# A change to a kernel

A Trainium2 kernel in raw Bass. Each change is traced through the code before it is run; then its result is given, and at the end why.

## The inputs

From the reference program:

~~~python
kernel_name = 'mk_audio_tower_d1_tok_audfeat512_r4_236433'
~~~

The reference program's inputs, by name, type and shape:

~~~text
x: float32 [16, 64, 750]
L0_tok_w1: float32 [202, 808]
L0_tok_b1: float32 [808]
L0_tok_w2: float32 [808, 128]
L0_tok_b2: float32 [128]
L0_attn_W_qkv: float32 [128, 1536]
L0_attn_W_out: float32 [512, 128]
L0_attn_b_out: float32 [128]
L0_ffn_Wr: float32 [128, 8]
L0_ffn_W1: float32 [8, 128, 512]
L0_ffn_b1: float32 [8, 512]
L0_ffn_W2: float32 [8, 512, 128]
L0_ffn_b2: float32 [8, 128]
~~~

## The kernel

This version passes the check below. Parts that the changes do not touch are left out, as marked.

~~~python
import math
from contextlib import ExitStack
import numpy as np
import concourse.bass as bass
from concourse import mybir
ds = bass.ds
class Tally:
    def __init__(self, sem):
        self.sem, self.base, self.k = sem, 0, 0
    def up(self, n=1):
        self.k += n
        return self.base + self.k
    def now(self):
        return self.base + self.k
    def enter(self, i, start, per):
        self.start, self.per, self.outer = start, per, self.base + self.k
        self.base, self.k = self.outer + (i - start) * per, 0
    def leave(self, trips):
        assert self.k == self.per, (self.k, self.per)
        self.base, self.k = self.outer + trips * self.per, 0
class Counts:
    def __init__(self, sems):
        self.t = {n: Tally(s) for n, s in sems.items()}
    def up(self, name, n=1):
        return self.t[name].up(n)
    def job(self, s):
        return s, self.t[f"slot{s}"].up()
    def enter(self, i, start, per):
        self.loop = per
        for n, k in per.items():
            self.t[n].enter(i, start, k)
    def leave(self, trips):
        for n in self.loop:
            self.t[n].leave(trips)
PLAN = [("turn", 0), ("turn", 1), ("out", 1), ("score", 4), ("mix", 0), ("relu", 2), ("score", 5), ("mix", 1),
        ("relu", 3), ("emb", 0),
        ("turn", 2), ("turn", 3), ("score", 6), ("mix", 2), ("score", 7), ("mix", 3), ("hid", 0), ("col2", 0),
        ("col1", 0), ("relu", 4), ("qk", 0), ("qk", 1), ("relu", 5), ("qk", 2), ("qk", 3), ("v", 0), ("v", 1),
        ("turn", 4), ("turn", 5), ("next", 0), ("mix", 4), ("next", 1), ("relu", 6), ("mix", 5), ("logit", 0),
        ("out", 0), ("relu", 7), ("hid", 1),
        ("turn", 6), ("turn", 7), ("next", 2), ("mix", 6), ("next", 3), ("mix", 7), ("relu next", 0),
        ("hid", 2), ("relu next", 1), ("hid", 3)]
NO_JOB = ("mix", "relu", "relu next")
BEFORE = ("emb", "col1", "qk", "v", "next", "relu next")
AFTER = (("out", 1), ("col2", 0), ("logit", 0))
START = [("first", 0), ("first", 1), ("first", 2), ("first", 3), ("emb", 0), ("col1", 0), ("qk", 0), ("qk", 1),
         ("qk", 2), ("qk", 3), ("next", 0), ("next", 1), ("v", 0), ("v", 1), ("next", 2), ("next", 3),
         ("hid", 0), ("hid", 1), ("relu next", 0), ("hid", 2), ("relu next", 1), ("hid", 3)]
END = [("out", 1), ("col2", 0), ("logit", 0)]
STEPS = [("residual", 1), ("second norm", 0), ("largest", 2), ("thresholds", 2), ("embeddings", 0), ("settle", 2),
         ("first norm", 0), ("largest", 3), ("thresholds", 3), ("settle", 3), ("largest", 0), ("logits", 0),
         ("thresholds", 0), ("residual", 0), ("settle", 0), ("largest", 1), ("thresholds", 1), ("settle", 1)]
STEPS_BEFORE = ("embeddings", "first norm") + tuple((s, d) for s in ("largest", "thresholds", "settle") for d in (0, 1))
STEPS_AFTER = (("residual", 1), "second norm", "logits")
def steps(first, last):
    skip = (STEPS_AFTER if first else ()) + (STEPS_BEFORE if last else ())
    return [(step, n) for step, n in STEPS if step not in skip and (step, n) not in skip]
def walk(c, plan, skip=()):
    at = 0
    for kind, n in plan:
        job = None
        if kind not in NO_JOB:
            if kind not in skip and (kind, n) not in skip:
                job = c.job(at % 3)
            at += 1
        elif kind == "mix" and n % 4 == 0:
            c.heads = c.job(3)
        if kind not in skip and (kind, n) not in skip:
            yield kind, n, job
def per_round(rounds):
    n = {f"slot{s}": 0 for s in range(4)}
    at = 0
    for kind, k in PLAN:
        if kind not in NO_JOB:
            n[f"slot{at % 3}"] += rounds
            at += 1
        elif kind == "mix" and k % 4 == 0:
            n["slot3"] += rounds
    return n
def audio_tower(nc, x, tok_w1, tok_b1, tok_w2, tok_b2, w_qkv, w_out, b_out, w_r, e_w1, e_b1, e_w2, e_b2,
                cos_c, sin_c, out):
    f32, bf16, i32 = mybir.dt.float32, mybir.dt.bfloat16, mybir.dt.int32
    ALU, ACT, AX = mybir.AluOpType, mybir.ActivationFunctionType, mybir.AxisListType
    RMAX, RADD = bass.bass_isa.ReduceOp.max, bass.bass_isa.ReduceOp.add
    P = 128
    B, CH, T = x.shape
    PATCH = 200
    S = -(-T // PATCH)
    BINS = PATCH // 2 + 1
    HALF = PATCH // 2
    HID = tok_w1.shape[1]
    D = tok_w2.shape[1]
    MT = 7
    MW = -(-HID // MT)
    MS = [min(MW, HID - MW * m) for m in range(MT)]
    ROWS = B * CH
    PARTS = ROWS * S // 1024
    XT = ROWS // P
    NTOK = ROWS * S
    NT = NTOK // P
    G = NTOK // 512
    SEQ = NTOK // B
    HEADS, DH = 8, 64
    INNER = HEADS * DH
    E = w_r.shape[1]
    F = e_w1.shape[2]
    CAP = min(1024, NTOK)
    CT = CAP // P
    EPS = 1e-5
    TINY = 1e-36
    SIGN, PI_BITS = -2147483648, 0x40490FDB
    LOWEST = -3.0e38
    rows2 = nc.dram_tensor("rows2", (NTOK, D), f32, kind="Internal").ap()
    ctx = ExitStack()
    with ctx:
        def sb(name, shape, dt=f32):
            return ctx.enter_context(nc.sbuf_tensor(name, shape, dt))
        def carve(name, words):
            area = sb(name, [P, words])
            def stage():
                at = [0]
                def cut(shape, dt=f32):
                    n = math.prod(shape[1:]) * (1 if dt != bf16 else 0.5)
                    lo = at[0]
                    at[0] += int(n)
                    assert at[0] <= words, (name, at[0])
                    v = area[0:shape[0], lo:at[0]]
                    if dt != f32:
                        v = v.bitcast(dt)
                    if len(shape) == 2:
                        return v
                    if len(shape) == 3:
                        return v.rearrange("p (a b) -> p a b", b=shape[2])
                    return v.rearrange("p (a b c) -> p a b c", b=shape[2], c=shape[3])
                return cut
            return stage
        front = carve("front", 23552)
        back = carve("back", 3 * NTOK)
        cut = front()
        x_cur = cut([P, 2, S * PATCH])
        even = cut([P, 2 * S, BINS])
        odd = cut([P, 2 * S, HALF - 1])
        even_t = cut([BINS, 1024])
        odd_t = cut([HALF - 1, 1024])
        re = [cut([BINS, 1024]) for i in range(2)]
        im = [cut([BINS, 1024]) for i in range(2)]
        pi_im = cut([BINS, 1024])
        re_sq = cut([BINS, 1024])
        im_sq = cut([BINS, 1024])
        mag_sq = cut([BINS, 1024])
        den = cut([BINS, 1024])
        cosb = cut([BINS, BINS])
        sinb = cut([HALF - 1, BINS])
        cut = back()
        f_mag = cut([BINS, NTOK])
        f_ang = cut([BINS, NTOK])
        f_cor = cut([BINS, NTOK])
        w1m = sb("w1m", [BINS, HID])
        w1a = sb("w1a", [BINS, HID])
        b1c = sb("b1c", [MW, MT])
        w2t = sb("w2t", [MW, MT, D])
        b2b = sb("b2b", [P, D])
        bob = sb("bob", [P, D])
        wqkv = sb("wqkv", [P, 3 * INNER])
        wo = sb("wo", [P, INNER // P, D])
        wr = sb("wr", [P, E])
        h = sb("h", [P, NT, D])
        hid = sb("hid", [MW, MT, 512])
        stats = sb("stats", [P, 4, 6])
        mv = sb("mv", [P, 4, 2])
        var_eps = sb("var_eps", [P, 4])
        rstd = sb("rstd", [P, 4])
        zero = sb("zero", [P, 1])
        minus_half = sb("minus_half", [P, 4])
        xn = sb("xn", [P, 4, D])
        xn2 = sb("xn2", [P, 4, D])
        cut = front()
        qk = [cut([P, 8, 512]) for i in range(2)]
        v_sb = [cut([P, 4, INNER]) for i in range(2)]
        NS = 4
# ... lines 181 to 184 left out
        cut = back()
        cut([P, 2 * NTOK])
        sc2 = cut([P, 8, SEQ])
        x2_t = cut([P, 512])
        emb = sb("emb", [P, 512])
        xcur = sb("xcur", [P, 512])
        top = sb("top", [P, 8, 16])
# ... lines 192 to 209 left out
        BITS = 30
# ... lines 211 to 216 left out
        not_before = sb("not_before", [P, P])
        cut = front()
        pr = cut([P, E, NT])
        seg32 = cut([P, E, NT])
# ... lines 221 to 241 left out
        cut = back()
# ... lines 243 to 252 left out
        ps = [ctx.enter_context(nc.psum_tensor(f"ps{i}", [P, 1024], f32)) for i in range(4)]
        names = ["slot0", "slot1", "slot2", "slot3",
                 "full0", "full1", "full2", "full3",
                 "free0", "free1", "free2", "free3",
                 "x_in", "zero_ok", "basis_in", "tok_w_in", "att_w_in", "const", "fold", "fold_used", "re_ok", "im_ok", "sq_ok", "msq_ok",
                 "mag_ok", "den_ok", "ratio_ok", "atan_ok", "feat_ok", "ve_ok", "rstd_ok", "xn_ok",
                 "xn2_ok", "relu_ok", "tau_ok", "more_ok", "pool_held", "held", "anymore_ok", "rows_out",
                 "mx_in", "mx_ok", "ex_in", "ex_ok", "sm_in", "sm_ok", "pr_ok", "round_ok", "rest_ok", "vals_ok", "cnt_in", "rk_in", "hot_ok",
                 "slots_ok", "ew_in0", "ew_in1", "xg_in0", "xg_in1", "xg_used", "y_ok", "y_out", "y_free", "ew_used"]
        sems = {n: None if n.startswith("slot") and n[4:].isdigit() else ctx.enter_context(nc.semaphore(n))
# ... lines 263 to 279 left out
        def _(sp):
# ... lines 281 to 284 left out
            with sp.Fori(0, NTOK // 1024) as i:
                sp.wait_ge(sems["fold_used"], i + 1)
                sp.dma_start(x_cur[:, :, 0:T], xr[ds(i * (2 * P), 2 * P), :].rearrange("(t p) n -> p t n", p=P))\
                    .then_inc(sems["x_in"], 16)
            sp.dma_start(w1m[:, :], tok_w1[0:BINS, :]).then_inc(sems["tok_w_in"], 16)
            sp.dma_start(w1a[:, :], tok_w1[BINS:2 * BINS, :]).then_inc(sems["tok_w_in"], 16)
            for m in range(MT):
                sp.dma_start(w2t[0:MS[m], m, :], tok_w2[m * MW:m * MW + MS[m], :]).then_inc(sems["tok_w_in"], 16)
                sp.dma_start(b1c[0:MS[m], m:m + 1], tok_b1[m * MW:m * MW + MS[m]].rearrange("(p a) -> p a", a=1))\
                    .then_inc(sems["tok_w_in"], 16)
            sp.dma_start(b2b[:, :], tok_b2.partition_broadcast(P)).then_inc(sems["tok_w_in"], 16)
            sp.dma_start(bob[:, :], b_out.partition_broadcast(P)).then_inc(sems["tok_w_in"], 16)
            sp.dma_start(wqkv[:, :], w_qkv).then_inc(sems["att_w_in"], 16)
            sp.dma_start(wo[:, :, :], w_out.rearrange("(k p) d -> p k d", p=P)).then_inc(sems["att_w_in"], 16)
# ... lines 299 to 321 left out
        def _(g):
# ... lines 323 to 339 left out
            g.engine_nop().then_inc(sems["const"], 1)
            def power():
                g.wait_ge(sems["ve_ok"], c.up("ve_ok"))
                g.tensor_tensor(rstd[:, :], var_eps[:, :], minus_half[:, :], ALU.pow)\
                    .then_inc(sems["rstd_ok"], 1)
            def anymore(d):
                g.wait_ge(sems["more_ok"], c.up("more_ok"))
                g.sem_inc(sems["pool_held"], 1)
                g.partition_all_reduce(more_all[:, d % 2, :], more[:, d % 2, :], P, RMAX)\
                    .then_inc(sems["anymore_ok"], 1)
            def attention_round(first=False, last=False):
                for step, n in steps(first, last):
                    if step in ("first norm", "second norm"):
                        power()
                    elif step == "thresholds":
                        anymore(n)
            def squares(i):
                g.wait_ge(sems["re_ok"], i + 1)
                if i:
                    g.wait_ge(sems["msq_ok"], i)
                g.tensor_tensor(re_sq[:, :], re[i % 2][:, :], re[i % 2][:, :], ALU.mult)
                g.wait_ge(sems["im_ok"], i + 1)
                g.tensor_tensor(im_sq[:, :], im[i % 2][:, :], im[i % 2][:, :], ALU.mult)
                g.drain()
                g.engine_nop().then_inc(sems["sq_ok"], 1)
            squares(0)
            for i in range(PARTS):
                if i + 1 < PARTS:
                    squares(i + 1)
                g.wait_ge(sems["den_ok"], i + 1)
                g.tensor_tensor(f_ang[:, i * 1024:(i + 1) * 1024], im[i % 2][:, :], den[:, :], ALU.mult)\
                    .then_inc(sems["ratio_ok"], 1)
            power()
            anymore(0)
            anymore(1)
            attention_round(first=True)
            with g.Fori(0, G // 2 - 2) as r:
                c.enter(r, 0, {"ve_ok": 4, "more_ok": 8})
                for _ in range(2):
                    attention_round()
                c.leave(G // 2 - 2)
            for _ in range(2):
                attention_round()
            attention_round(last=True)
            power()
            g.wait_ge(sems["mx_in"], 1)
            g.partition_all_reduce(c8[1][:, :], c8[0][:, :], P, RMAX).then_inc(sems["mx_ok"], 1)
            g.wait_ge(sems["sm_in"], 1)
            g.partition_all_reduce(c8[3][:, :], c8[2][:, :], P, RADD).then_inc(sems["sm_ok"], 1)
            g.wait_ge(sems["ex_ok"], 1)
            g.tensor_copy(vals[:, :, :, 0], iota_r[:, 0:NT].unsqueeze(1).to_broadcast([P, E, NT]))
            g.tensor_copy(vals[:, :, :, 1], iota_p[:, :].unsqueeze(1).to_broadcast([P, E, NT]))
            g.wait_ge(sems["round_ok"], 1)
            g.tensor_tensor(rest[:, :, :], pr[:, :, :], vals[:, :, :, 2], ALU.subtract).then_inc(sems["rest_ok"], 1)
            g.wait_ge(sems["round_ok"], 2)
            g.tensor_tensor(vals[:, :, :, 4], rest[:, :, :], vals[:, :, :, 3], ALU.subtract)
# ... lines 396 to 399 left out
            def gather(e, p):
                g.wait_ge(sems["slots_ok"], e + 1)
                g.wait_ge(sems["xg_used"], e + 1)
                g.sem_inc(sems["pool_held"], 1)
                for s in range(CT):
                    g.indirect_dma_start(xg[p][:, s, :], None, rows2[:, :],
                                         bass.IndirectOffsetOnAxis(ap=gather_at[p][:, s:s + 1], axis=0))\
                        .then_inc(sems[f"xg_in{p}"], 16)
            def scatter(e, p, first=False):
                g.wait_ge(sems["y_ok"], e + 1)
                if not first:
                    g.wait_ge(sems["y_out"], e * (16 * CT))
                g.sem_inc(sems["y_free"], 1)
                for s in range(CT):
                    g.indirect_dma_start(orow[:, :], bass.IndirectOffsetOnAxis(ap=add_at[p][:, s:s + 1], axis=0),
                                         y[p][:, s, :], None, compute_op=ALU.add)\
                        .then_inc(sems["y_out"], 16)
# ... lines 417 to 419 left out
            gather(2, 0)
            scatter(0, 0, first=True)
            with g.Fori(0, (E - 4) // 2) as n:
                for p in range(2):
# ... lines 424 to 430 left out
        def _(a):
            c = Counts(sems)
            a.dma_start(cosb[:, :], cos_c).then_inc(sems["basis_in"], 16)
            a.dma_start(sinb[:, :], sin_c).then_inc(sems["basis_in"], 16)
            def filled(job):
                a.wait_ge(sems[f"full{job[0]}"], job[1])
            def empty(job, dst, cols, func=ACT.Copy, **kw):
                filled(job)
                s = job[0]
                a.activation(dst, ps[s][:, 0:cols], func, **kw).then_inc(sems[f"free{s}"], 1)
            def columns(i):
                for s, (k, dst) in enumerate(((BINS, even_t), (HALF - 1, odd_t))):
                    filled(c.job(s))
                    for t in range(2):
                        last = a.activation(
                            dst[:, t * 512:(t + 1) * 512].rearrange("k (r s) -> k s r", s=S),
                            ps[s][0:k, t * 512:(t + 1) * 512].rearrange("k (s r) -> k s r", s=S), ACT.Copy)
                    last.then_inc(sems[f"free{s}"], 1)
            def real_imaginary(i):
                if i > 1:
                    a.wait_ge(sems["ratio_ok"], i - 1)
                filled(c.job(2))
                a.activation(re[i % 2][:, :], ps[2][0:BINS, :], ACT.Copy).then_inc(sems["free2"], 1)
                a.drain().then_inc(sems["re_ok"], 1)
                filled(c.job(3))
                a.activation(im[i % 2][:, :], ps[3][0:BINS, :], ACT.Identity, bias=zero[0:BINS, :])\
                    .then_inc(sems["free3"], 1)
                a.drain().then_inc(sems["im_ok"], 1)
            def half_phase(groups):
                for t in groups:
                    a.wait_ge(sems["ratio_ok"], t // 2 + 1)
                    a.activation(f_ang[:, t * 512:(t + 1) * 512], f_ang[:, t * 512:(t + 1) * 512], ACT.Arctan)\
                        .then_inc(sems["atan_ok"], 1)
            a.wait_ge(sems["zero_ok"], 1)
            columns(0)
            real_imaginary(0)
            for i in range(PARTS):
                if i + 1 < PARTS:
                    columns(i + 1)
                a.wait_ge(sems["msq_ok"], i + 1)
                a.activation(f_mag[:, i * 1024:(i + 1) * 1024], mag_sq[:, :], ACT.Sqrt).then_inc(sems["mag_ok"], 1)
                if i + 1 < PARTS:
                    real_imaginary(i + 1)
            half_phase(range(2))
            a.wait_ge(sems["tok_w_in"], 16 * (4 + 2 * MT))
            def attention_round(t, p, plan=PLAN, skip=()):
                for kind, n, job in walk(c, plan, skip):
                    if kind in ("first", "hid"):
                        filled(job)
                        for m in range(2 * n, min(2 * n + 2, MT)):
                            last = a.activation(hid[0:MS[m], m, :], ps[job[0]][0:MS[m], m % 2 * 512:(m % 2 + 1) * 512],
                                                ACT.Gelu, bias=b1c[0:MS[m], m:m + 1])
                        last.then_inc(sems[f"free{job[0]}"], 1)
                    elif kind == "emb":
                        empty(job, emb[:, :], 512)
                        if type(t) is int and t < 0:
                            half_phase(range(2, G))
                    elif kind == "col1":
                        empty(job, xcur[:, :], 512)
                    elif kind == "col2":
                        empty(job, x2_t[:, :], 512)
                    elif kind == "qk":
                        empty(job, qk[1 - p][:, 2 * n:2 * n + 2, :].rearrange("p a n -> p (a n)"), 1024,
                              scale=DH ** -0.5 if n < 2 else 1.0)
                    elif kind == "v":
                        empty(job, v_sb[1 - p][:, 2 * n:2 * n + 2, :].rearrange("p a n -> p (a n)"), 1024)
                    elif kind in ("score", "next"):
                        empty(job, sc[n % NS][:, :, :].rearrange("p a n -> p (a n)"), 1024)
                    elif kind in ("relu", "relu next"):
                        a.wait_ge(sems["tau_ok"], (t + 1 if kind == "relu next" else t) * 4 + (n // 2 + 1))
                        for r in range(4):
                            a.activation(prob[n % NS][:, r, :], sc[n % NS][:, r, :], ACT.Relu,
                                         bias=minus_tau[:, n // 2 % 2, n % 2 * 4 + r:n % 2 * 4 + r + 1])
                        a.drain().then_inc(sems["relu_ok"], 1)
                    elif kind == "turn":
                        empty(job, prob_t[n % 2][:, :, :].rearrange("p a n -> p (a n)"), 1024)
                    elif kind == "mix" and n % 4 == 3:
                        empty(c.heads, o_t[:, :, :].rearrange("p a n -> p (a n)"), 1024)
            attention_round(-1, 1, START)
            attention_round(0, 0, skip=AFTER)
            with a.Fori(0, G // 2 - 2) as r:
# ... lines 512 to 515 left out
            attention_round(G - 3, 1)
            attention_round(G - 2, 0, skip=("hid",))
            attention_round(G - 1, 1, skip=("hid",) + BEFORE)
            attention_round(G, 0, END)
            a.wait_ge(sems["ex_in"], 1)
# ... lines 521 to 528 left out
            def expert_columns():
                empty(c.job(2), xg_t[:, :], 1024)
            def expert_gelus(n, p):
                a.wait_ge(sems[f"ew_in{p}"], (n + 1) * 64)
                for m in range(F // P):
                    empty(c.job(m % 2), eh[:, m, :], 1024, ACT.Gelu, bias=eb1[p][:, m:m + 1])
# ... lines 535 to 547 left out
        def _(t_):
            c = Counts(sems)
            mm = nc.tensor.matmul
            def slot(job):
                c.hidden.pop(job[0], None)
                t_.wait_ge(sems[f"free{job[0]}"], job[1])
                return ps[job[0]]
            def emptied(job):
                t_.wait_ge(sems[f"free{job[0]}"], job[1] + 1)
            def done(job, ins):
                ins.then_inc(sems[f"full{job[0]}"], 1)
# ... lines 559 to 561 left out
            with t_.Fori(0, NTOK // 1024) as i:
                c.enter(i, 0, {"fold": 2} | {f"slot{s}": 1 for s in range(4)})
                jobs = [c.job(s) for s in range(4)]
                for s, (src, k) in enumerate(((even, BINS), (odd, HALF - 1))):
                    t_.wait_ge(sems["fold"], c.up("fold"))
                    o = slot(jobs[s])
                    for q in range(2 * S):
                        last = nc.tensor.transpose(o[0:k, q * P:(q + 1) * P], src[:, q, :], ident[:, :])
                    done(jobs[s], last)
                t_.wait_ge(sems["basis_in"], 32)
                for s, basis, cols in ((2, cosb, even_t), (3, sinb, odd_t)):
                    emptied(jobs[s - 2])
                    o = slot(jobs[s])
                    for q in range(2):
                        last = mm(o[0:BINS, q * 512:(q + 1) * 512], basis[:, :], cols[:, q * 512:(q + 1) * 512],
                                  start=True, stop=True)
                    done(jobs[s], last)
                c.leave(NTOK // 1024)
            def attention_round(t, p, plan=PLAN, skip=()):
                c.hidden = {s: (s, c.t[f"slot{s}"].now()) for s in range(3)}
                qkv, turned, heads = [], {}, {1: (3, c.t["slot3"].now())}
                for kind, n, job in walk(c, plan, skip):
                    if kind in ("first", "hid"):
                        g = t + 1 if kind == "first" else t + 2
                        if n == 0:
                            t_.wait_ge(sems["feat_ok"], g + 1)
                        o = slot(job)
                        if kind == "first":
                            c.hidden[job[0]] = job
                        for m in range(2 * n, min(2 * n + 2, MT)):
                            for w, f in ((w1m, f_mag), (w1a, f_ang)):
                                last = mm(o[0:MS[m], m % 2 * 512:(m % 2 + 1) * 512], w[:, m * MW:m * MW + MS[m]],
                                          f[:, ds(g * 512, 512)], start=(w is w1m), stop=(w is w1a))
                        done(job, last)
                    elif kind == "emb":
                        o = slot(job)
                        for gelu in c.hidden.values():
                            emptied(gelu)
                        for j in range(4):
                            for m in range(MT):
                                last = mm(o[:, j * D:(j + 1) * D], hid[0:MS[m], m, j * P:(j + 1) * P],
                                          w2t[0:MS[m], m, :], start=(m == 0), stop=(m == MT - 1))
                        done(job, last)
                    elif kind in ("col1", "col2"):
                        src, ok, g = (xn, "xn_ok", t + 2) if kind == "col1" else (xn2, "xn2_ok", t)
                        t_.wait_ge(sems[ok], g)
                        o = slot(job)
                        for j in range(4):
                            last = nc.tensor.transpose(o[:, j * P:(j + 1) * P], src[:, j, :], ident[:, :])
                        done(job, last)
                        if kind == "col1":
                            columns = job
                        else:
                            columns2 = job
                    elif kind == "qk":
                        if n == 0:
                            emptied(columns)
                        o = slot(job)
                        for q in range(2):
# ... lines 621 to 624 left out
                        qkv.append(job)
                    elif kind == "v":
                        o = slot(job)
                        for q in range(2):
# ... lines 629 to 631 left out
                        qkv.append(job)
                    elif kind in ("score", "next"):
                        b, hp = divmod(n, 4)
                        z = qk[1 - p if kind == "next" else p]
                        o = slot(job)
                        if kind == "next" and n == 0:
                            for g in {g[0]: g for g in qkv if g[0] != job[0]}.values():
                                emptied(g)
# ... lines 640 to 645 left out
                        done(job, last)
                    elif kind == "turn":
                        t_.wait_ge(sems["relu_ok"], t * 8 + (n + 1))
                        o = slot(job)
# ... lines 650 to 656 left out
                        turned[n] = job
                    elif kind == "mix":
                        b, hp = divmod(n, 4)
                        if hp == 0:
# ... lines 661 to 671 left out
                        if hp == 3:
                            done(c.heads, last)
                    elif kind == "out":
                        emptied(heads[n])
                        o = slot(job)
# ... lines 677 to 680 left out
                        done(job, last)
                    elif kind == "logit":
                        emptied(columns2)
                        o = slot(job)
# ... lines 685 to 687 left out
                        done(job, last)
            t_.wait_ge(sems["tok_w_in"], 16 * (4 + 2 * MT))
            t_.wait_ge(sems["att_w_in"], 48)
            attention_round(-1, 1, START)
            attention_round(0, 0, skip=AFTER)
            with t_.Fori(0, G // 2 - 2) as r:
# ... lines 694 to 697 left out
            attention_round(G - 3, 1)
            attention_round(G - 2, 0, skip=("hid",))
            attention_round(G - 1, 1, skip=("hid",) + BEFORE)
            attention_round(G, 0, END)
            def total(n, ins, cols):
                t_.wait_ge(sems["cnt_in"], n + 1)
                job = c.job(0)
                done(job, mm(slot(job)[:, 0:cols], ones[:, :], ins, start=True, stop=True))
# ... lines 706 to 717 left out
            def expert_slots(e):
                t_.wait_ge(sems["hot_ok"], e + 1)
                job = c.job(3)
                o = slot(job)
                for j in range(NT):
                    last = mm(o[:, 0:5 * CT], lo_hot[:, j, :], hi_val[:, j, :, :].rearrange("p v s -> p (v s)"),
                              start=(j == 0), stop=(j == NT - 1))
                done(job, last)
            def expert_columns(n, p):
                t_.wait_ge(sems[f"xg_in{p}"], (n + 1) * (16 * CT))
                job = c.job(2)
                o = slot(job)
                for s in range(CT):
                    last = nc.tensor.transpose(o[:, s * P:(s + 1) * P], xg[p][:, s, :], ident[:, :])
                done(job, last)
                return job
            def expert_hidden(n, p):
                t_.wait_ge(sems[f"ew_in{p}"], (n + 1) * 64)
                emptied((2, c.t["slot2"].now()))
                t_.sem_inc(sems["xg_used"], 1)
                jobs = []
                for m in range(F // P):
                    jobs.append(c.job(m % 2))
                    o = slot(jobs[-1])
                    for q in range(CAP // 512):
                        last = mm(o[:, q * 512:(q + 1) * 512], ew1[p][:, m * P:(m + 1) * P],
                                  xg_t[:, q * 512:(q + 1) * 512], start=True, stop=True)
                    done(jobs[-1], last)
                return jobs
            def expert_out(p, hidden):
                for job in hidden:
                    emptied(job)
                job = c.job(3)
                o = slot(job)
                for s in range(CT):
                    for k in range(F // P):
                        last = mm(o[:, s * D:(s + 1) * D], eh[:, k, s * P:(s + 1) * P], ew2[p][:, k, :],
                                  start=(k == 0), stop=(k == F // P - 1))
                done(job, last)
# ... lines 757 to 772 left out
        def _(v):
            c = Counts(sems)
            def filled(job):
                v.wait_ge(sems[f"full{job[0]}"], job[1])
                return ps[job[0]]
            def emptied(job):
                v.wait_ge(sems[f"free{job[0]}"], job[1] + 1)
            def free(job, ins):
                ins.then_inc(sems[f"free{job[0]}"], 1)
# ... lines 782 to 786 left out
            v.drain().then_inc(sems["zero_ok"], 1)
            def fold(i):
                xv = x_cur[:, :, :].rearrange("p t (s n) -> p (t s) n", n=PATCH)
                if i:
                    for s in range(2):
                        v.wait_ge(sems[f"full{s}"], i)
                v.wait_ge(sems["x_in"], (i + 1) * 16)
                v.tensor_copy(even[:, :, 0:BINS:HALF], xv[:, :, 0:BINS:HALF])
                v.tensor_tensor(even[:, :, 1:HALF], xv[:, :, 1:HALF], xv[:, :, PATCH - 1:HALF:-1], ALU.add)\
                    .then_inc(sems["fold"], 1)
                v.tensor_tensor(odd[:, :, :], xv[:, :, 1:HALF], xv[:, :, PATCH - 1:HALF:-1], ALU.subtract)\
                    .then_inc(sems["fold"], 1)
                v.drain().then_inc(sems["fold_used"], 1)
            def features(groups):
                for t in groups:
                    v.wait_ge(sems["atan_ok"], t + 1)
                    fa = f_ang[:, t * 512:(t + 1) * 512]
                    v.scalar_tensor_tensor(fa, fa, 2.0, f_cor[:, t * 512:(t + 1) * 512], ALU.mult, ALU.add)\
                        .then_inc(sems["feat_ok"], 1)
            def phases(i):
                part = slice(i * 1024, (i + 1) * 1024)
                r, m = re[i % 2], im[i % 2]
                for s in range(4):
                    c.job(s)
                v.wait_ge(sems["im_ok"], i + 1)
                v.tensor_scalar(pi_im[:, :].bitcast(i32), m[:, :].bitcast(i32), SIGN, PI_BITS,
                                ALU.bitwise_and, ALU.bitwise_or)
                v.drain()
                v.wait_ge(sems["re_ok"], i + 1)
                v.scalar_tensor_tensor(f_cor[:, part], r[:, :], 0.0, pi_im[:, :], ALU.is_lt, ALU.mult)
                v.wait_ge(sems["sq_ok"], i + 1)
                v.scalar_tensor_tensor(mag_sq[:, :], re_sq[:, :], TINY, im_sq[:, :], ALU.add, ALU.add)\
                    .then_inc(sems["msq_ok"], 1)
                if i + 2 < PARTS:
                    fold(i + 2)
                v.wait_ge(sems["mag_ok"], i + 1)
                if i:
                    v.wait_ge(sems["ratio_ok"], i)
                v.scalar_tensor_tensor(den[:, :].bitcast(i32), r[:, :].bitcast(i32), SIGN,
                                       f_mag[:, part].bitcast(i32), ALU.bitwise_and, ALU.bitwise_or)
                v.drain()
                v.tensor_tensor(den[:, :], den[:, :], r[:, :], ALU.add)
                if i + 1 == PARTS:
                    features(range(1))
                v.drain()
                v.reciprocal(den[:, :], den[:, :]).then_inc(sems["den_ok"], 1)
            fold(0)
            fold(1)
            for i in range(PARTS):
                phases(i)
            features(range(1, 2))
            v.wait_ge(sems["tok_w_in"], 16 * (4 + 2 * MT))
            def largest(d, jobs):
                for u in range(2):
                    emptied(jobs[u])
                v.sem_inc(sems["held"], 1)
                v.drain()
                for r in range(8):
                    v.max(top[:, r, 0:8], sc[(2 * d + r // 4) % NS][:, r % 4, :])
            def thresholds(d):
                q = d % 2
                v.drain()
                for r in range(8):
                    v.match_replace(sc2[:, r, :], top[:, r, 0:8], sc[(2 * d + r // 4) % NS][:, r % 4, :], LOWEST)
                v.drain()
                for r in range(8):
                    v.max(top[:, r, 8:16], sc2[:, r, :])
                v.drain()
                v.tensor_tensor_scan(csum[:, :, :].rearrange("p r n -> p (r n)"),
                                     seg16[:, :, :].rearrange("p r n -> p (r n)"),
                                     top[:, :, :].rearrange("p r n -> p (r n)"), 0.0, ALU.mult, ALU.add)
                v.drain()
                v.scalar_tensor_tensor(cand[:, :, :], csum[:, :, :], -1.0, inv16[:, :, :], ALU.add, ALU.mult)
                v.drain()
                v.tensor_reduce(tau[:, q, :], cand[:, :, :], AX.X, ALU.max)
                v.drain()
                v.tensor_tensor(above[:, :], top[:, :, 15], tau[:, q, :], ALU.is_gt)
                v.drain()
                v.tensor_reduce(more[:, q, 0:2], above[:, :].rearrange("p (u r) -> p u r", r=4), AX.X, ALU.max)
                v.tensor_reduce(more[:, q, 2:3], above[:, :], AX.X, ALU.max)
                v.drain().then_inc(sems["more_ok"], 1)
# ... lines 868 to 894 left out
            def again(d, u, depth):
                newton(d, u)
                with v.If(v.value_load(go[0:1, 0:1], min_val=0, max_val=1) > 0):
                    if depth:
                        again(d, u, depth - 1)
                    else:
                        with v.Fori(0, 24):
                            with v.If(v.value_load(go[0:1, 0:1], min_val=0, max_val=1) > 0):
                                newton(d, u)
            def settle(d):
                q = d % 2
                v.wait_ge(sems["anymore_ok"], c.up("anymore_ok"))
                v.sem_inc(sems["held"], 1)
                with v.If(v.value_load(more_all[0:1, q, 2:3], min_val=0, max_val=1) > 0):
                    for u in range(2):
                        with v.If(v.value_load(more_all[0:1, q, u:u + 1], min_val=0, max_val=1) > 0):
                            again(d, u, 2)
                v.drain()
                v.tensor_scalar(minus_tau[:, q, :], tau[:, q, :], -1.0, None, ALU.mult).then_inc(sems["tau_ok"], 1)
            def attention_round(t, skip=()):
                jobs = {(k, n): job for k, n, job in walk(c, PLAN, skip)}
                for step, n in steps(("out", 1) not in jobs, ("emb", 0) not in jobs):
                    if step == "largest":
                        kind, u = ("next", 2 * n) if n < 2 else ("score", 2 * n)
                        largest(n, [jobs[kind, u], jobs[kind, u + 1]])
                    elif step == "thresholds":
                        thresholds(n)
                    elif step == "settle":
                        settle(n)
                    elif step == "residual":
                        residual(jobs["out", n], t - n, n)
                    elif step == "second norm":
                        second_norm(t - 1)
                    elif step == "embeddings":
                        embeddings(jobs["emb", 0], t + 1)
                    elif step == "first norm":
                        first_norm(t + 1)
                    elif step == "logits":
                        logits(jobs["logit", 0], t - 1)
            def residual(job, t, b):
                o = filled(job)
                tiles = h[:, ds(t * 4 + 2 * b, 2), :]
                free(job, v.tensor_tensor(tiles, tiles, o[:, 0:2 * D].rearrange("p (j d) -> p j d", d=D), ALU.add))
            def embeddings(job, t):
                tiles = h[:, ds(t * 4, 4), :]
                emptied(job)
                v.sem_inc(sems["held"], 1)
                v.tensor_tensor(tiles, emb[:, :].rearrange("p (j d) -> p j d", d=D),
                                b2b[:, :].unsqueeze(1).to_broadcast([P, 4, D]), ALU.add)
            def first_norm(t):
                tiles = h[:, ds(t * 4, 4), :]
                layernorm(v, c, tiles, xn).then_inc(sems["xn_ok"], 1)
                v.drain()
                v.tensor_tensor(tiles, tiles, bob[:, :].unsqueeze(1).to_broadcast([P, 4, D]), ALU.add)
            def second_norm(t):
                v.wait_ge(sems["rows_out"], t * 16 + 1)
                v.sem_inc(sems["held"], 1)
                layernorm(v, c, h[:, ds(t * 4, 4), :], xn2).then_inc(sems["xn2_ok"], 1)
            def logits(job, t):
                free(job, v.tensor_copy(lg[:, :, ds(t * 4, 4)].rearrange("p e j -> p j e"),
                                        filled(job)[:, 0:4 * E].rearrange("p (j e) -> p j e", e=E)))
            jobs = {(k, n): job for k, n, job in walk(c, START)}
            embeddings(jobs["emb", 0], 0)
            first_norm(0)
            features(range(2, G))
            largest(0, [jobs["next", 0], jobs["next", 1]])
            thresholds(0)
            settle(0)
            largest(1, [jobs["next", 2], jobs["next", 3]])
            thresholds(1)
            settle(1)
            attention_round(0, AFTER)
            with v.Fori(0, G // 2 - 2) as r:
                c.enter(r, 0, per_round(2) | {"rstd_ok": 4, "anymore_ok": 8})
                attention_round(r * 2 + 1)
                attention_round(r * 2 + 2)
                c.leave(G // 2 - 2)
            attention_round(G - 3)
            attention_round(G - 2, ("hid",))
            attention_round(G - 1, ("hid",) + BEFORE)
            jobs = {(k, n): job for k, n, job in walk(c, END)}
            residual(jobs["out", 1], G - 1, 1)
            second_norm(G - 1)
            logits(jobs["logit", 0], G - 1)
            def over_tokens(m):
                return m[:, :].unsqueeze(2).to_broadcast([P, E, NT])
            def flat(m):
                return m[:, :, :].rearrange("p e j -> p (e j)")
            v.drain()
            v.tensor_reduce(c8[0][:, :], lg[:, :, :], AX.X, ALU.max).then_inc(sems["mx_in"], 1)
            v.wait_ge(sems["mx_ok"], 1)
            v.tensor_tensor(lg[:, :, :], lg[:, :, :], over_tokens(c8[1]), ALU.subtract).then_inc(sems["ex_in"], 1)
            v.wait_ge(sems["ex_ok"], 1)
            v.tensor_reduce(c8[2][:, :], pr[:, :, :], AX.X, ALU.add).then_inc(sems["sm_in"], 1)
            v.wait_ge(sems["sm_ok"], 1)
# ... lines 990 to 997 left out
            def counted(ins):
                ins.then_inc(sems["free0"], 1)
# ... lines 1000 to 1027 left out
            def ranks(mask):
                v.drain().then_inc(sems["rk_in"], 1)
                filled(c.job(0))
                v.tensor_tensor_scan(flat(rank), flat(seg32), ps[0][:, 512:512 + E * NT], 0.0, ALU.mult, ALU.add)
                v.drain()
                v.tensor_tensor(flat(rank), flat(rank), ps[0][:, 0:E * NT], ALU.add).then_inc(sems["free0"], 1)
                v.drain()
# ... lines 1035 to 1043 left out
            v.tensor_scalar(lo_i[:, :, :], rank_i[:, :, :], P - 1, None, ALU.bitwise_and)
            v.tensor_scalar(hi_i[:, :, :], rank_i[:, :, :], int(math.log2(P)), None, ALU.logical_shift_right)
            v.drain()
            v.wait_ge(sems["vals_ok"], 1)
            v.sem_inc(sems["held"], 1)
            def one_hots(e):
# ... lines 1050 to 1063 left out
                v.drain().then_inc(sems["hot_ok"], 1)
            def slots(n, p, first=False):
                e = n * 2 + p
                job = c.job(3)
# ... lines 1068 to 1072 left out
                v.tensor_copy(slot_i[:, ds(e, 1), :].rearrange("p e s -> p (e s)"), slot_f[:, :])
                if not first:
                    v.wait_ge(sems[f"xg_in{p}"], n * (16 * CT))
                v.tensor_copy(gather_at[p][:, :], slot_f[:, :])
# ... lines 1077 to 1094 left out
            for p in range(2):
                slots(0, p, first=True)
                one_hots(1 + p)
            with v.Fori(0, E // 2 - 2) as n:
# ... lines 1099 to 1111 left out
_INS = ['x', 'L0_tok_w1', 'L0_tok_b1', 'L0_tok_w2', 'L0_tok_b2', 'L0_attn_W_qkv', 'L0_attn_W_out', 'L0_attn_b_out',
        'L0_ffn_Wr', 'L0_ffn_W1', 'L0_ffn_b1', 'L0_ffn_W2', 'L0_ffn_b2']
_OUT = ((16, 256, 128), 'float32')
def spectrum_bases(patch=200):
    k, n = np.arange(patch // 2 + 1), np.arange(patch // 2 + 1)
    angle = 2.0 * np.pi * ((n[:, None] * k[None, :]) % patch) / patch
    cosines, sines = np.cos(angle), -np.sin(angle)
    sines[:, 0] = 0.0
    sines[:, -1] = 0.0
    return cosines.astype(np.float32), sines[1:-1].astype(np.float32)
def build(nc, shapes):
    args = [nc.dram_tensor(f"in_{n}_dram", shape, dt, kind="ExternalInput").ap() for n, shape, dt in shapes]
    cosines, sines = spectrum_bases()
    cos_c = nc.dram_tensor("cosines", cosines.shape, mybir.dt.float32, kind="ExternalInput").ap()
    sin_c = nc.dram_tensor("sines", sines.shape, mybir.dt.float32, kind="ExternalInput").ap()
    out = nc.dram_tensor("out_0_dram", _OUT[0], mybir.dt.float32, kind="ExternalOutput").ap()
    audio_tower(nc, *args, cos_c, sin_c, out)
# ... lines 1129 to 1144 left out
~~~

## The check

Each version is built for the chip and then run in the instruction-level simulator with its race detector on. The run must end, and the outputs must be finite and agree with the reference within bounds. A version can fail by a data race, a semaphore race, a deadlock, NaN or inf, wrong values, a read of memory that it has not written, or a refusal by the build. The simulator fills memory that was never written with NaN and refuses most reads of bytes that still belong to an earlier tile.

## Change 1, to the kernel above

~~~diff
--- before.py
+++ after.py
@@ -40,12 +40,13 @@
         ("out", 0), ("relu", 7), ("hid", 1),
         ("turn", 6), ("turn", 7), ("next", 2), ("mix", 6), ("next", 3), ("mix", 7), ("relu next", 0),
         ("hid", 2), ("relu next", 1), ("hid", 3)]
-NO_JOB = ("mix", "relu", "relu next")
+NO_JOB = ("mix", "relu", "relu next", "magnitudes", "half phases")
 BEFORE = ("emb", "col1", "qk", "v", "next", "relu next")
 AFTER = (("out", 1), ("col2", 0), ("logit", 0))
-START = [("first", 0), ("first", 1), ("first", 2), ("first", 3), ("emb", 0), ("col1", 0), ("qk", 0), ("qk", 1),
-         ("qk", 2), ("qk", 3), ("next", 0), ("next", 1), ("v", 0), ("v", 1), ("next", 2), ("next", 3),
-         ("hid", 0), ("hid", 1), ("relu next", 0), ("hid", 2), ("relu next", 1), ("hid", 3)]
+START = [("first", 0), ("first", 1), ("first", 2), ("first", 3), ("magnitudes", 3), ("emb", 0), ("col1", 0),
+         ("qk", 0), ("qk", 1), ("qk", 2), ("qk", 3), ("next", 0), ("next", 1), ("v", 0), ("v", 1), ("next", 2),
+         ("next", 3), ("hid", 0), ("half phases", 2), ("hid", 1), ("relu next", 0), ("hid", 2), ("relu next", 1),
+         ("half phases", 3), ("hid", 3)]
 END = [("out", 1), ("col2", 0), ("logit", 0)]
 STEPS = [("residual", 1), ("second norm", 0), ("largest", 2), ("thresholds", 2), ("embeddings", 0), ("settle", 2),
          ("first norm", 0), ("largest", 3), ("thresholds", 3), ("settle", 3), ("largest", 0), ("logits", 0),
@@ -366,10 +367,11 @@
             for i in range(PARTS):
                 if i + 1 < PARTS:
                     squares(i + 1)
+                else:
+                    power()
                 g.wait_ge(sems["den_ok"], i + 1)
                 g.tensor_tensor(f_ang[:, i * 1024:(i + 1) * 1024], im[i % 2][:, :], den[:, :], ALU.mult)\
                     .then_inc(sems["ratio_ok"], 1)
-            power()
             anymore(0)
             anymore(1)
             attention_round(first=True)
@@ -456,22 +458,23 @@
                 a.activation(im[i % 2][:, :], ps[3][0:BINS, :], ACT.Identity, bias=zero[0:BINS, :])\
                     .then_inc(sems["free3"], 1)
                 a.drain().then_inc(sems["im_ok"], 1)
-            def half_phase(groups):
-                for t in groups:
-                    a.wait_ge(sems["ratio_ok"], t // 2 + 1)
+            def magnitudes(i):
+                a.wait_ge(sems["msq_ok"], i + 1)
+                a.activation(f_mag[:, i * 1024:(i + 1) * 1024], mag_sq[:, :], ACT.Sqrt).then_inc(sems["mag_ok"], 1)
+            def half_phases(i):
+                a.wait_ge(sems["ratio_ok"], i + 1)
+                for t in (2 * i, 2 * i + 1):
                     a.activation(f_ang[:, t * 512:(t + 1) * 512], f_ang[:, t * 512:(t + 1) * 512], ACT.Arctan)\
                         .then_inc(sems["atan_ok"], 1)
             a.wait_ge(sems["zero_ok"], 1)
             columns(0)
             real_imaginary(0)
-            for i in range(PARTS):
-                if i + 1 < PARTS:
-                    columns(i + 1)
-                a.wait_ge(sems["msq_ok"], i + 1)
-                a.activation(f_mag[:, i * 1024:(i + 1) * 1024], mag_sq[:, :], ACT.Sqrt).then_inc(sems["mag_ok"], 1)
-                if i + 1 < PARTS:
-                    real_imaginary(i + 1)
-            half_phase(range(2))
+            for i in range(PARTS - 1):
+                columns(i + 1)
+                magnitudes(i)
+                real_imaginary(i + 1)
+                if i:
+                    half_phases(i - 1)
             a.wait_ge(sems["tok_w_in"], 16 * (4 + 2 * MT))
             def attention_round(t, p, plan=PLAN, skip=()):
                 for kind, n, job in walk(c, plan, skip):
@@ -483,8 +486,10 @@
                         last.then_inc(sems[f"free{job[0]}"], 1)
                     elif kind == "emb":
                         empty(job, emb[:, :], 512)
-                        if type(t) is int and t < 0:
-                            half_phase(range(2, G))
+                    elif kind == "magnitudes":
+                        magnitudes(n)
+                    elif kind == "half phases":
+                        half_phases(n)
                     elif kind == "col1":
                         empty(job, xcur[:, :], 512)
                     elif kind == "col2":
@@ -826,16 +831,15 @@
                                        f_mag[:, part].bitcast(i32), ALU.bitwise_and, ALU.bitwise_or)
                 v.drain()
                 v.tensor_tensor(den[:, :], den[:, :], r[:, :], ALU.add)
+                if i > 1:
+                    features(range(2 * i - 4, 2 * i - 2))
                 if i + 1 == PARTS:
-                    features(range(1))
+                    v.wait_ge(sems["tok_w_in"], 16 * (4 + 2 * MT))
+                    c.start = {(k, n): job for k, n, job in walk(c, START)}
+                    embeddings(c.start["emb", 0], 0)
+                    first_norm(0)
                 v.drain()
                 v.reciprocal(den[:, :], den[:, :]).then_inc(sems["den_ok"], 1)
-            fold(0)
-            fold(1)
-            for i in range(PARTS):
-                phases(i)
-            features(range(1, 2))
-            v.wait_ge(sems["tok_w_in"], 16 * (4 + 2 * MT))
             def largest(d, jobs):
                 for u in range(2):
                     emptied(jobs[u])
@@ -953,16 +957,18 @@
             def logits(job, t):
                 free(job, v.tensor_copy(lg[:, :, ds(t * 4, 4)].rearrange("p e j -> p j e"),
                                         filled(job)[:, 0:4 * E].rearrange("p (j e) -> p j e", e=E)))
-            jobs = {(k, n): job for k, n, job in walk(c, START)}
-            embeddings(jobs["emb", 0], 0)
-            first_norm(0)
-            features(range(2, G))
+            fold(0)
+            fold(1)
+            for i in range(PARTS):
+                phases(i)
+            jobs = c.start
             largest(0, [jobs["next", 0], jobs["next", 1]])
             thresholds(0)
             settle(0)
             largest(1, [jobs["next", 2], jobs["next", 3]])
             thresholds(1)
             settle(1)
+            features(range(G - 4, G))
             attention_round(0, AFTER)
             with v.Fori(0, G // 2 - 2) as r:
                 c.enter(r, 0, per_round(2) | {"rstd_ok": 4, "anymore_ok": 8})
~~~

### Trace

1. The diff, in order.
 - `NO_JOB` gains "magnitudes" and "half phases".
 - `START` gains ("magnitudes", 3) after the "first" entries, ("half phases", 2) after ("hid", 0), and ("half phases", 3) before ("hid", 3).
 - Pool: `power()` moves from after the PARTS loop to the last trip, before `g.wait_ge(sems["den_ok"], i + 1)`. Touches var_eps, rstd, ve_ok, rstd_ok.
 - Act: `half_phase` becomes `half_phases(i)`, and the msq_ok wait and Sqrt of the prologue loop become `magnitudes(i)`. The prologue loop runs PARTS - 1 trips. The "emb" branch loses `half_phase(range(2, G))`. Touches f_mag, f_ang, mag_sq, msq_ok, mag_ok, ratio_ok, atan_ok.
 - Vector: `features` moves into `phases(i)` for i > 1. Embeddings and first norm of group 0 move between the den add and the reciprocal of the last part. `features(range(G - 4, G))` goes after settle(1). Touches f_ang, f_cor, h, xn, den, feat_ok, xn_ok.

2. Sizes. The transposes fill 1024 columns with 2*S blocks of 128, so S = 4. The output (16, 256, 128) gives NTOK = 4096, hence PARTS = 4 and G = 8. New Act order: columns(0), RI(0); trip 0: columns(1), mag(0), RI(1); trip 1: columns(2), mag(1), RI(2), half(0); trip 2: columns(3), mag(2), RI(3), half(1); then START with mag(3), half(2), half(3). All eight Arctan groups occur, in order 0..7, so atan_ok still matches `t + 1`.

3. Do the new NO_JOB kinds shift job numbers? `walk` raises `at` only for kinds outside NO_JOB and takes no job for the new kinds, so the slots are unchanged on every engine. PE has no branch for the new kinds and skips them. The vector's START walk happens after the fourth `c.job(s)` round, so each slot base is 4, as on the other engines. `embeddings` and `first_norm` are defined before the moved loop calls them.

4. Deadlock in the middle trip? phases(2) waits mag_ok 3, and mag(2) follows columns(3), which needs fold(3), issued in phases(1). features(0,1) need atan_ok 2 from half(0), which needs ratio_ok 1; Pool reaches that after squares(1) and den_ok 1. RI(3) waits ratio_ok 2, which needs squares(2) (re_ok 3, msq_ok 2) and den_ok 2. Every one of these is produced earlier.

5. Deadlock in the last trip? phases(3) waits mag_ok 4. Act gives it after the four "first" jobs, which PE fills once feat_ok is 1, given in phases(2). features(2,3) need atan_ok 4 from half(1), already issued. `embeddings` waits for Act's emb copy, which follows mag(3); its msq_ok 4 comes earlier in phases(3). The layernorm needs rstd_ok from Pool; Pool's trip 3 runs `power()` before waiting den_ok 4, so it is not stuck behind the later reciprocal. The layernorm body is left out; its ve_ok/rstd_ok use is taken from `power`. No cycle appears.

6. Does sc2 overwrite f_cor groups still to be read by the late features(4..7)? The second back stage skips 2*4096 words, so sc2 (8*256 = 2048 words) covers back words 8192..10239, which is f_cor groups 0..3. Those were read in phases(2) and phases(3) on the same engine, with drains in between. x2_t covers group 4, but "col2" first runs in round 1, behind xn2_ok, which the vector gives after these features. Lines 192 to 209 are partly hidden and are not judged.

7. Which wait left with `half_phase(range(2, G))`? In "emb", Act waited ratio_ok for t up to 7: `a.wait_ge(sems["ratio_ok"], t // 2 + 1)`, that is ratio_ok >= 4, before it went on to "qk", "next" and "v". Now nothing on Act waits ratio_ok 4 until ("half phases", 3), near the end of START. Those kinds write the second `front()` stage, which shares bytes with the first.

8. Offsets in front, in words. First stage: x_cur 0..1599, even to 2407, odd to 3199, even_t to 4223, odd_t to 5247, re[0] to 6271, re[1] to 7295, im[0] 7296..8319, im[1] 8320..9343, pi_im to 10367, re_sq to 11391, im_sq to 12415, mag_sq to 13439, den 13440..14463. Second stage: qk[0] 0..4095, qk[1] 4096..8191, v_sb[0] 8192..10239.

9. START runs with p = 1, so ("v", 0) writes `v_sb[1 - p][:, 0:2, :]`, which is v_sb[0] words 8192..9215. These cover im[1] words 8320..9215 on partitions 0..100. Pool's last trip reads `im[i % 2]` with i = 3, that is im[1], in the multiply that raises ratio_ok to 4.

10. Is that read ordered before Act's write by some other path? Pool's multiply waits den_ok 4, raised by the reciprocal. On the vector the reciprocal is issued after `first_norm(0)`, whose layernorm raises xn_ok. PE "col1" waits only xn_ok 1; then Act col1, PE qk, Act qk, PE next, Act next, and PE v follow through full/free counts. None of these needs den_ok 4 or ratio_ok 4. rstd_ok comes from `power()`, which precedes the multiply on Pool, so it orders nothing after it. The next feat_ok wait on PE is in ("hid", 0), after "v", and asks for 2, already given in phases(2). PE lines 629 to 631 are hidden; the printed frame of "v" has only `slot(job)`, a wait on free.

11. Can the earlier Act waits cover it? RI(3) waits ratio_ok 2; half(1) waits 2. Neither reaches 4. The Trainium skill's overview says engines have their own streams and meet only through semaphores, so Act's write of v_sb[0] and Pool's read of im[1] are unordered. The Vector's reciprocal and Pool's multiply must be outrun by several PE and Act jobs for the bytes to be right, which is timing and not order.

12. Other places. qk[0] covers x_cur, even, odd and part of even_t, whose last readers come before the xn_ok chain, so it is clean. The den area very probably lies under the score buffers too, but their cuts are in hidden lines 181 to 184, so this is only supporting. f_mag part 3 is written by mag(3), and PE reads of groups 6 and 7 wait for feat_ok 7 and 8, after atan.

13. Weighing: counts agree and no cycle was found. The one fault is an ordering lost with the ratio_ok 4 wait: Act's ("v", 0) write of front words 8320..9215 against Pool's last read of im[1]. It is missing on every schedule, so the race detector is expected to report a data race. Wrong values would follow only if the write actually wins.

Verdict before the run: it fails with a data race (chance of passing: 6 in 100).

### Result

The version failed with a data race.

~~~text
RaceCondition: Single-core race (core 0)
WRITE(front) without proper synchronization with prior op READ(front) which is Pool instruction #49, but this WRITE is only synchronized with Pool instructions through #48.
Prior Instruction I-233 :  PL TensorTensor wait:S[den_ok]>=4 out=[dt.float32@back_set+7168:[[12288, 101], [1, 1024]]] in=[dt.float32@front_set+8320:[[23552, 101], [1, 1024]], dt.float32@front_set+13440:[[23552, 101], [1, 1024]]] op=AluOpType.mult  update:S[ratio_ok]++1
Current Instruction I-820 : ACT Activation wait:S[full2]>=8 out=[dt.float32@front_set+13312:[[23552, 128], [1, 1024]]] in=[dt.float32@ps2_set:[[1024, 128], [1, 1024]], 0, 1, 0] func=ActivationFunctionType.Copy  update:S[free2]++1
~~~

## Trying a fix

Steps 7 and 11 found the lost ratio_ok 4 wait. `full2` >= 8 is ("next", 1): its write at 13312 crosses `den` (13440), as step 12 suspected, before step 9's `im[1]`. Act needs that wait before this write, after "emb", on which the reciprocal depends; ("v", 0) follows.

~~~diff
--- before.py
+++ after.py
@@ -501,4 +501,6 @@
                         empty(job, v_sb[1 - p][:, 2 * n:2 * n + 2, :].rearrange("p a n -> p (a n)"), 1024)
                     elif kind in ("score", "next"):
+                        if plan is START and n == 1:
+                            a.wait_ge(sems["ratio_ok"], PARTS)
                         empty(job, sc[n % NS][:, :, :].rearrange("p a n -> p (a n)"), 1024)
                     elif kind in ("relu", "relu next"):
~~~

Waiting for `ratio_ok` 4 orders Pool's last reads of `den` and `im[1]` before the writes of ("next", 1) and ("v", 0). The write of ("next", 0) ends at word 13311, short of `den`. No cycle arises: the reciprocal needs Act's earlier "emb" copy, and Pool's `power()` precedes its multiply. No count changes. The remaining risk is a second fault hidden in the moved features or in left-out lines, which seems small. Chance of passing: 87 in 100.

The patched version passed the check.

The run confirms that one wait before ("next", 1) cures the fault; the patched version was not run on a chip. The later ("v", 0) write is covered too. The wait gives up the overlap of Pool's last multiply with the scalar engine's copies from ("next", 1) on. The forecast's "ends at word 13311" guesses at left-out lines: the cut of `sc` is not printed, though 13312 for the next buffer makes it likely.

## Why change 1 failed

Two engines' accesses to the same bytes, at least one of them a write, need a semaphore path between them; the message and the Trainium skill's overview give this rule. Before the change, `half_phase(range(2, G))` in "emb" held every later START copy behind Pool's last multiply, and `embeddings` followed the last reciprocal.

A chip has no such order either. If the copy landed early, f_ang would be corrupt; whether timing would allow it is not run.

The trace in hindsight. The decisive steps are 7 and 10: the lost ratio_ok 4 wait and an xn_ok chain that bypasses den_ok 4. Step 13 is false in "The one fault is an ordering lost with the ratio_ok 4 wait: Act's ("v", 0) write". That wait ordered at least two pairs, and the reported one is the earlier ("next", 1) against den. Step 12 had den only as "supporting", resting on the hidden sc cuts; the message's 13312 settles that overlap at 896 words, 13440..14335. Step 11 is backwards in "must be outrun by several PE and Act jobs for the bytes to be right": the bytes are right only if the reciprocal and Pool's multiply finish before those jobs reach the write. The ("v", 0) pair on im[1], words 8320..9215, was by the printed lines a race too, though not reported; the PE lines 629 to 631 and 640 to 645 on that path are left out.

To carry over. When work is moved ahead of a wait in a kernel whose stages share one carved area, list every later write into that area and check that a semaphore path still reaches it from the last reads and writes of the old bytes on other engines.
